# A change to a kernel

A Trainium2 kernel in raw Bass. Each change is traced through the code before it is run; then its result is given, and at the end why.

## The inputs

From the reference program:

~~~python
kernel_name = 'mk_early_fusion_d1_tok_img768_r4_fdeb7d'
~~~

The reference program's inputs, by name, type and shape:

~~~text
x: float32 [64, 1, 224, 224]
txt: float32 [64, 32, 192]
L0_tok_proj_w: float32 [96, 1, 16, 16]
L0_tok_proj_b: float32 [96]
L0_tok_off_w: float32 [512, 1, 16, 16]
L0_tok_off_b: float32 [512]
L0_tok_mod_w: float32 [256, 1, 16, 16]
L0_tok_mod_b: float32 [256]
L0_tok_reg_w: float32 [96, 1, 16, 16]
L0_attn_qkv_w: float32 [576, 192]
L0_attn_qkv_b: float32 [576]
L0_attn_grassman_scale: float32 []
L0_attn_conv_w: float32 [12, 24]
L0_attn_conv_b: float32 [12]
L0_attn_proj_w: float32 [192, 192]
L0_attn_proj_b: float32 [192]
L0_ffn_W1: float32 [768, 192]
L0_ffn_b1: float32 [768]
L0_ffn_W2: float32 [192, 768]
L0_ffn_b2: float32 [192]
L0_ffn_s_gelu: float32 []
L0_ffn_s_out: float32 []
~~~

## The kernel

This version passes the check below. Parts that the changes do not touch are left out, as marked.

~~~python
from contextlib import ExitStack
import concourse.bass as bass
from concourse import mybir
F32 = mybir.dt.float32
BF16 = mybir.dt.bfloat16
ALU = mybir.AluOpType
ACT = mybir.ActivationFunctionType
AX_X = mybir.AxisListType.X
B = 64
IMG = 224
PATCH = 16
GRID = IMG // PATCH
NP = GRID * GRID
NT = 32
N = NP + NT
D = 192
HALF = D // 2
K = PATCH * PATCH
H = 12
HD = D // H
HG = H // 2
C = HG * HD
FF = 768
EPS = 1e-5
T0, T1 = 128, N - 128
PAIRS = B * GRID * GRID // 2 // 128
WIN_R, WIN_C = PATCH + 2, 2 * PATCH + 2
CONV = 3 * K + HALF
NS = 10
NCH = -(-N // NS)
ROWS1 = 64
ONE_ROW = ROWS1 + NS * HG
EXW = NCH * NS * HG + 4
MAGIC = 12582912.0
def view(base, *dims):
    return bass.AP(base.tensor, base.offset, [list(base.ap[0]), *[list(d) for d in dims]])
class Tally:
    def __init__(self, base):
        self.value = base
    def next(self):
        self.value = self.value + 1
        return 1
def in_pairs(eng, steps, body):
    body(0, 0)
    body(0, 1)
    with eng.Fori(1, steps // 2) as i:
        body(i, 0)
        body(i, 1)
    if steps % 2:
        body(steps // 2, 0)
def pipelined(eng, steps, front, back):
    def two_steps(i):
        front(i, 1)
        back(i, 0)
        front(i + 1, 0)
        back(i, 1)
# ... lines 57 to 67 left out
def tokenize(nc, io, tokens, far):
    with ExitStack() as ctx:
        def sb(name, shape, dt=F32):
            return ctx.enter_context(nc.sbuf_tensor("a_" + name, shape, dt))
        def ps(name, shape):
            return ctx.enter_context(nc.psum_tensor("a_" + name, shape, F32))
        def sem(name):
            return ctx.enter_context(nc.semaphore(name))
        def two(make, name, *a):
            return [make(f"{name}{b}", *a) for b in range(2)]
# ... lines 78 to 113 left out
        def _(sp):
# ... lines 115 to 119 left out
            def load(i, b):
                g = 2 * i + b
                sp.wait_ge(conv_done[b][1], i)
                sp.dma_start(patch_t[b][:], io["patches_t"][g]).then_inc(patch_in[b], 16)
                sp.wait_ge(sampled_done[b], i)
                sp.dma_start(window[b][:], io["windows"][g]).then_inc(window_in[b], 16)
                if not (isinstance(i, int) and i == 0):
                    store(g - 2, b, i)
            def store(g, b, done):
                sp.wait_ge(token_done[b], done)
                sp.dma_start(tokens[g], token[b][:]).then_inc(stored[b], 16)
# ... lines 131 to 136 left out
        def _(pool):
            nc.gpsimd.memset(ones3[:], 1.0).then_inc(setup, 1)
# ... lines 139 to 144 left out
            def convolve(i, b):
                g = 2 * i + b
                pe.wait_ge(patch_in[b], 16 * (i + 1))
                for u in range(2):
                    pe.wait_ge(conv_read[u], g)
                    for out, lo, hi in ((off_ps[u], 0, 2 * K), (mod_ps[u], 2 * K, CONV)):
                        nc.tensor.matmul(out[:, 0:hi - lo], ones3[:], bias3[:, lo:hi], start=True, stop=False)
                        for c in range(2):
                            last = nc.tensor.matmul(out[:, 0:hi - lo], patch_t[b][:, c, u, :], conv_w[:, c, lo:hi],
                                                    start=False, stop=c == 1)
                    last.then_inc(conv_done[b][u], 1)
# ... lines 156 to 180 left out
                    def to(kind):
                        return view(hat[b][:, kind, 0, PATCH * u:], [2 * K, 2], [2 * PATCH, PATCH], [1, PATCH])
# ... lines 183 to 197 left out
            def copy_out(i, b):
                act.wait_ge(turned[b], i + 1)
                act.wait_ge(def_done[b], i)
                nc.scalar.activation(sampled_t[b][:], turn_ps[b][:], ACT.Copy).then_inc(turned_out[b], 1)
                act.wait_ge(def_done[b], i + 1)
                nc.scalar.activation(token[b][:, :, HALF:D],
                                     def_ps[b][:, 0:D].rearrange("p (u h) -> p u h", u=2),
                                     ACT.Copy).then_inc(token_done[b], 1)
# ... lines 206 to 226 left out
                def pixels(dx):
                    return view(window[b][:, 1 + dx:], [WIN_C, 3], [WIN_C, PATCH], [1, 2 * PATCH])
                def across(kind):
                    return view(hat[b][:, kind, 1, :], [0, 3], [2 * PATCH, PATCH], [1, 2 * PATCH])
                def rows(tile):
                    return tile[:].rearrange("p f (y x) -> p f y x", y=PATCH)
# ... lines 233 to 257 left out
def resample(nc, io, tokens, far):
    W = IMG + 2
    with ExitStack() as ctx:
        def sb(name, shape, dt=F32):
            return ctx.enter_context(nc.sbuf_tensor("r_" + name, shape, dt))
        def ps(name, shape):
            return ctx.enter_context(nc.psum_tensor("r_" + name, shape, F32))
        def sem(name):
            return ctx.enter_context(nc.semaphore("r_" + name))
        def two(make, name, *a):
            return [make(f"{name}{b}", *a) for b in range(2)]
# ... lines 269 to 369 left out
        def _(act):
            act.wait_ge(flag_done, 4)
            with act.If(act.value_load(flag[0:1, 0:1]) != 0):
                with act.Fori(0, PAIRS) as g:
                    for u in range(2):
                        act.wait_ge(conv_done, 2 * g + u + 1)
                        nc.scalar.activation(mask[:], mod_ps[:, 0:K], ACT.Sigmoid).then_inc(mask_done, 1)
                        nc.scalar.activation(token[:, u, 0:HALF], mod_ps[:, K:K + HALF], ACT.Copy).then_inc(token_done, 1)
                        act.wait_ge(turned, 2 * g + u + 1)
                        nc.scalar.activation(sampled_t[:], turn_ps[:, :, 0:128], ACT.Copy).then_inc(turned_out, 1)
                        act.wait_ge(def_done, 2 * g + u + 1)
                        nc.scalar.activation(token[:, u, HALF:D], def_ps[:, 0:HALF], ACT.Copy).then_inc(token_done, 1)
# ... lines 382 to 397 left out
                        def chained(ins):
                            ins.then_inc(step_done, step.next())
                            dve.wait_ge(step_done, step.value)
# ... lines 401 to 429 left out
def qkv(nc, io, tokens, scratch):
    img = tokens.rearrange("g p (u d) -> (g p u) d", u=2).rearrange("(b n) d -> b n d", n=NP)
    with ExitStack() as ctx:
        def sb(name, shape, dt=F32):
            return ctx.enter_context(nc.sbuf_tensor("b_" + name, shape, dt))
        def ps(name, shape):
            return ctx.enter_context(nc.psum_tensor("b_" + name, shape, F32))
        def sem(name):
            return ctx.enter_context(nc.semaphore("b_" + name))
        def two(make, name, *a):
            return [make(f"{name}{b}", *a) for b in range(2)]
# ... lines 441 to 471 left out
        def _(sp):
            sp.dma_start(w[:], io["qkv_w"]).then_inc(w_in, 16)
            sp.dma_start(ident[:], io["ident"]).then_inc(w_in, 16)
            def load(i, b):
                g = 2 * i + b
                sp.wait_ge(normed_done[b], i)
                sp.dma_start(h[b][:, 0, :], img[g, 0:T0]).then_inc(h_in[b], 16)
                sp.dma_start(h[b][0:NP - T0, 1, :], img[g, T0:NP]).then_inc(h_in[b], 16)
                sp.dma_start(h[b][NP - T0:T1, 1, :], io["txt"][g]).then_inc(h_in[b], 16)
            in_pairs(sp, B, load)
# ... lines 482 to 487 left out
            def store(i, b):
                g = 2 * i + b
                for t in range(2):
                    pool.wait_ge(qk_out[t], g + 1)
                pool.dma_start(scratch["top"][g], qk[b][0:HD, 0, :]).then_inc(top_stored[b], 16)
                pool.wait_ge(v_out[b], 2 * (i + 1))
                pool.dma_start(scratch["v"][g, 0:T0], v[b][:, 0]).then_inc(v_stored[b], 16)
                pool.dma_start(scratch["v"][g, T0:N], v[b][0:T1, 1]).then_inc(v_stored[b], 16)
                pool.wait_ge(gram_out[b], i + 1)
                pool.dma_start(scratch["gram"][g], gram[b][:]).then_inc(gram_stored[b], 16)
                pool.wait_ge(qk_t_out[b], i + 1)
                pool.dma_start(scratch["qk_t"][g], qk_t[b][:]).then_inc(qk_t_stored[b], 16)
# ... lines 500 to 565 left out
            def back(i, b):
                act.wait_ge(qk_used[b], i + 1)
                act.wait_ge(qk_t_stored[b], 16 * i)
                nc.scalar.activation(qk_t[b][:].rearrange("p (a c) n -> p a (c n)", a=2), turn_ps[0:C, :, 0:2 * N],
                                     ACT.Copy).then_inc(qk_t_out[b], 1)
# ... lines 571 to 603 left out
            def back(i, b):
                g = 2 * i + b
                dve.wait_ge(gram_done, g + 1)
                dve.wait_ge(gram_stored[b], 16 * i)
                nc.vector.tensor_copy(gram[b][:], gram_ps[0:C, 0:4 * C].rearrange("p (r c) -> p r c", r=4))\
                  .then_inc(gram_out[b], 1)
            pipelined(dve, B, front, back)
def scratch_tensors(nc):
    def dram(name, shape):
        return nc.dram_tensor("s_" + name, shape, F32, kind="Internal").ap()
    return {
        "top": dram("top", (B, HD, 2 * D)),
        "v": dram("v", (B, N, D)),
        "gram": dram("gram", (B, C, 4, C)),
        "qk_t": dram("qk_t", (B, C, 4, N)),
        "rinv": dram("rinv", (2, B, 2, C, HD)),
        "h2": dram("h2", (B * N, D)),
    }
def factor(nc, scratch):
    with ExitStack() as ctx:
        def sb(name, shape):
            return ctx.enter_context(nc.sbuf_tensor("c_" + name, shape, F32))
        def sem(name):
            return ctx.enter_context(nc.semaphore("c_" + name))
        S = HD * HD
# ... lines 629 to 643 left out
        def at(tile, row, column, rows, columns, by_row=HD, by_column=1):
            return view(tile[:, 0, HD * row + column:], [S, H], [by_row, rows], [by_column, columns])
        @block.sync
        def _(sp):
            for t in range(2):
                part = slice(B * t, B * t + B)
                sp.dma_start(top[part], scratch["top"][:, :, D * t:D * t + D]).then_inc(loaded, 16)
                for h in range(H):
                    f = HD * (h % HG)
                    sp.dma_start(gram[part, h, :].rearrange("b (i d) -> b i d", i=HD),
                                 scratch["gram"][:, f:f + HD, 2 * t + h // HG, f:f + HD]).then_inc(loaded, 16)
            sp.wait_ge(inv_done, 1)
            sp.dma_start(scratch["rinv"].rearrange("t b f c d -> (t b) (f c d)"),
                         out[:].rearrange("p h s -> p (h s)")).then_inc(stored, 16)
            sp.wait_ge(stored, 16)
        @block.gpsimd
        def _(pool):
            nc.gpsimd.memset(low[:], 0.0).then_inc(zeroed, 1)
            nc.gpsimd.memset(low_inv[:], 0.0).then_inc(zeroed, 1)
            pool.wait_ge(zeroed, 2)
            for tile in (low, low_inv):
                nc.gpsimd.memset(view(tile[:, 0, 0:], [S, H], [HD + 1, HD]), 1.0).then_inc(zeroed, 1)
        @block.scalar
        def _(act):
            act.wait_ge(diag_done, 1)
            nc.scalar.activation(root[:], view(gram[:, 0, 0:], [S, H], [HD + 1, HD]), ACT.Sqrt).then_inc(root_done, 1)
# ... lines 670 to 672 left out
            def chained(ins):
                ins.then_inc(step_done, step.next())
                dve.wait_ge(step_done, step.value)
# ... lines 676 to 723 left out
NPAIR = (NCH + 1) // 2
SPLIT = 5
HEAD_AT = 6
def attention_walk(eng, head, dots, mix, norm, turn, weigh, project):
    def pairs(before, at, after, lo, hi):
        def stage(step, p):
            if p < 0:
                if before:
                    step(*before, p + NPAIR)
            elif p < NPAIR:
                step(*at, p)
            elif after:
                step(*after, p - NPAIR)
        for p in range(lo, hi):
# ... lines 738 to 741 left out
            stage(turn, p - 2)
            if p in (HEAD_AT, HEAD_AT + 1) and after:
                head(*after, p - HEAD_AT)
            if p == 3 and before:
                weigh(*before)
            if p == 4 and before:
                project(*before)
    head(0, 0, 0)
# ... lines 750 to 753 left out
    def two_images(i):
        pairs(None, (i, 0), (i, 1), SPLIT, NPAIR)
        pairs((i, 0), (i, 1), None, 0, SPLIT)
        pairs(None, (i, 1), (i + 1, 0), SPLIT, NPAIR)
        pairs((i, 1), (i + 1, 0), None, 0, SPLIT)
# ... lines 759 to 770 left out
def attend(nc, io, tokens, scratch):
    img = tokens.rearrange("g p (u d) -> (g p u) d", u=2).rearrange("(b n) d -> b n d", n=NP)
    h2 = scratch["h2"].rearrange("(b n) d -> b n d", n=N)
    ROWS = NS * H
    NPAD = NCH * NS
    with ExitStack() as ctx:
        def sb(name, shape, dt=F32):
            return ctx.enter_context(nc.sbuf_tensor("d_" + name, shape, dt))
        def ps(name, shape):
            return ctx.enter_context(nc.psum_tensor("d_" + name, shape, F32))
        def sem(name):
            return ctx.enter_context(nc.semaphore("d_" + name))
        def two(make, name, *a):
            return [make(f"{name}{b}", *a) for b in range(2)]
# ... lines 785 to 825 left out
        def upto(g, p):
            value = g * NPAIR + p + 1
            return max(value, 0) if isinstance(value, int) else value
        def in_pair(p):
            return min(2, NCH - 2 * p)
        @block.sync
        def _(sp):
# ... lines 833 to 835 left out
            def load(i, b):
# ... lines 837 to 840 left out
                for t in range(2):
                    sp.dma_start(rinv[b][:, 2 * t:2 * t + 2, :], scratch["rinv"][t, g].rearrange("f c d -> c f d"))\
                      .then_inc(rinv_in[b], 16)
                if isinstance(i, int) and i == 0:
                    sp.wait_ge(setup, 2)
                sp.wait_ge(v32_done[b], i)
                sp.dma_start(v[b][:, 0], scratch["v"][g, 0:T0]).then_inc(v_in[b], 16)
                sp.dma_start(v[b][0:T1, 1], scratch["v"][g, T0:N]).then_inc(v_in[b], 16)
                sp.wait_ge(res_done[b], i)
                if not (isinstance(i, int) and i == 0):
                    store(g - 2, b)
                sp.dma_start(h[b][:, 0, :], img[g, 0:T0]).then_inc(h_in[b], 16)
                sp.dma_start(h[b][0:NP - T0, 1, :], img[g, T0:NP]).then_inc(h_in[b], 16)
                sp.dma_start(h[b][NP - T0:T1, 1, :], io["txt"][g]).then_inc(h_in[b], 16)
            def store(g, b):
                sp.dma_start(h2[g, 0:T0], res[b][:, 0, :]).then_inc(stored[b], 16)
                sp.dma_start(h2[g, T0:N], res[b][0:T1, 1, :]).then_inc(stored[b], 16)
# ... lines 858 to 879 left out
            def head(i, b, part):
                if part == 1:
                    return
                pool.wait_ge(rinv_in[b], 32 * (i + 1))
                pool.wait_ge(on_done[1 - b], i + b)
                nc.gpsimd.tensor_tensor(rinv_block[:], view(rinv[b][:, 0, :], [HD, 4], [0, HG], [1, HD]),
                                        view(head_of[:], [0, 4], [1, HG], [0, HD]), ALU.mult).then_inc(blocks_done[b], 1)
                pool.wait_ge(v_in[b], 32 * (i + 1))
                pool.wait_ge(weighed[b], i)
                pool.sem_inc(fence)
                nc.gpsimd.tensor_copy(view(v32[b][:, 0, 0, :], [4 * HD, H], [3 * HD, 2], [1, HD]),
                                      view(v[b][:, 0, :], [2 * HD, H], [HD, 2], [1, HD])).then_inc(v32_done[b], 1)
            def nothing(*_):
                pass
# ... lines 894 to 926 left out
            def mix(i, b, p):
                g = 2 * i + b
                pe.wait_ge(squared, upto(g, p))
                pe.wait_ge(exp_done, upto(g, p - 2))
                for c in range(in_pair(p)):
                    last = nc.tensor.matmul(mix_ps[p % 2][0:ROWS, N * c:N * c + N], mix_w[0:ONE_ROW + 1, :, :],
                                            square[p % 2][0:ONE_ROW + 1, c, :], start=True, stop=True)
                last.then_inc(mixed, 1)
            def turn(i, b, p):
                g = 2 * i + b
                pe.wait_ge(normed, upto(g, p))
                pe.wait_ge(turned_out, upto(g, p - 2))
                for c in range(in_pair(p)):
                    for t in range(2):
                        at = ROWS * (2 * t + c)
                        last = nc.tensor.transpose(turn_ps[p % 2][:, at:at + ROWS],
                                                   prob[p % 3][:, c, 128 * t:128 * t + 128], ident[0:ROWS, 0:ROWS])
                last.then_inc(turned, 1)
            def weigh(i, b):
                g = 2 * i + b
                pe.wait_ge(turned_out, upto(g, NPAIR - 1))
                pe.wait_ge(v32_done[b], i + 1)
                for x in range(H):
                    pair = x // 2
                    rows, c = 2 * HD * (pair % 3), pair // 3
                    for t, keys in tiles:
                        last = nc.tensor.matmul(out_ps[rows:rows + 2 * HD, N * c:N * c + N], v32[b][0:keys, t, x, :],
                                                prob_t[b][0:keys, t, x, 0:N], start=(x % 2, t) == (0, 0),
                                                stop=(x % 2, t) == (1, 1))
                last.then_inc(weighed[b], 1)
            def project(i, b):
                g = 2 * i + b
                pe.wait_ge(o_t_done, g + 1)
                for n, rows in tiles:
                    for c in range(2):
                        last = nc.tensor.matmul(out_ps[0:rows, D * n:D * n + D], o_t[0:C + 1 - c, c, T0 * n:T0 * n + rows],
                                                out_w[0:C + 1 - c, c, :], start=c == 0, stop=c == 1)
                last.then_inc(projected, 1)
            def nothing(*_):
                pass
# ... lines 967 to 970 left out
            def head(i, b, part):
                if part == 1:
                    return
                act.wait_ge(on_done[b], i + 1)
                nc.scalar.activation(k_on[b][:], k_ps[0:C, 0:2 * N].rearrange("p (c n) -> p c n", c=2),
                                     ACT.Copy).then_inc(k_on_done, 1)
            def dots(i, b, p):
                g = 2 * i + b
                act.wait_ge(dots_done, upto(g, p))
                act.wait_ge(mixed, upto(g, p - 2))
                n = in_pair(p)
                nc.scalar.activation(square[p % 2][0:ONE_ROW, 0:n, :],
                                     dots_ps[p % 2][0:ONE_ROW, 0:n * N].rearrange("p (c n) -> p c n", c=n),
                                     ACT.Square).then_inc(squared, 1)
            def mix(i, b, p):
                g = 2 * i + b
                act.wait_ge(lows_done, upto(g, p))
                act.wait_ge(turned, upto(g, p - 3))
                act.wait_ge(normed, upto(g, p - 2))
                for c in range(in_pair(p)):
                    last = nc.scalar.activation(prob[p % 3][:, c, 0:N], mix_ps[p % 2][0:ROWS, N * c:N * c + N], ACT.Exp,
                                                scale=-1.0, bias=low[p % 2][:, c:c + 1],
                                                accum_out=total[p % 2][:, c:c + 1])
                last.then_inc(exp_done, 1)
            def weigh(i, b):
                g = 2 * i + b
                act.wait_ge(weighed[b], i + 1)
                act.wait_ge(projected, g)
                nc.scalar.activation(o_t[0:C], out_ps[0:C, 0:2 * N].rearrange("p (c n) -> p c n", c=2),
                                     ACT.Copy).then_inc(o_t_done, 1)
            def nothing(*_):
                pass
            attention_walk(act, head, dots, mix, nothing, nothing, weigh, nothing)
        @block.vector
        def _(dve):
            dve.wait_ge(setup, 12)
            dve.wait_ge(const_in, 96)
            nc.vector.tensor_tensor(mix_sum[:], mix_raw[:, 0, :], mix_raw[:, 1, :], ALU.add).then_inc(mix_ready, 1)
            dve.wait_ge(mix_ready, 1)
            nc.vector.tensor_scalar(mix_sum[:], mix_sum[:], mix_scale[:], -1.0, ALU.mult, ALU.mult).then_inc(mix_ready, 1)
            dve.wait_ge(mix_ready, 2)
            nc.vector.tensor_tensor(mix_w[:], view(mix_sum[:], [1, H], [0, NS]), view(mix_here[:], [0, H], [1, NS]),
                                    ALU.mult).then_inc(mix_ready, 1)
            def head(i, b, half):
                dve.wait_ge(on_done[b], i + 1)
                nc.vector.tensor_tensor(view(spread[b][:, half, :], [HG, N], [1, HG]),
                                        view(q_ps[0:C, N * half:N * half + 1], [1, N], [0, HG]),
                                        view(head_of[:], [0, N], [1, HG]), ALU.mult).then_inc(spread_done, 1)
            def mix(i, b, p):
                g = 2 * i + b
                n = in_pair(p)
                dve.wait_ge(mixed, upto(g, p))
                dve.wait_ge(exp_done, upto(g, p - 2))
                nc.vector.tensor_reduce(low[p % 2][:, 0:n], mix_ps[p % 2][0:ROWS, 0:n * N].rearrange(
                    "p (c n) -> p c n", c=n), AX_X, ALU.min).then_inc(lows_done, 1)
            def norm(i, b, p):
                g = 2 * i + b
                n = in_pair(p)
                dve.wait_ge(exp_done, upto(g, p))
                nc.vector.reciprocal(inv[p % 2][:, 0:n], total[p % 2][:, 0:n]).then_inc(inv_done, 1)
                dve.wait_ge(inv_done, upto(g, p))
                for c in range(n):
                    last = nc.vector.tensor_scalar(prob[p % 3][:, c, 0:N], prob[p % 3][:, c, 0:N],
                                                   inv[p % 2][:, c:c + 1], None, ALU.mult)
                last.then_inc(normed, 1)
            def turn(i, b, p):
                g = 2 * i + b
                n = in_pair(p)
                dve.wait_ge(turned, upto(g, p))
                dve.wait_ge(weighed[b], i)
                for t in range(2):
                    last = nc.vector.tensor_copy(view(prob_t[b][:, t, 0, 2 * NS * p:], [NS, n], [NPAD, H], [1, NS]),
                                                 view(turn_ps[p % 2][:, 2 * ROWS * t:], [ROWS, n], [NS, H], [1, NS]))
                last.then_inc(turned_out, 1)
            def project(i, b):
                g = 2 * i + b
                dve.wait_ge(projected, g + 1)
                dve.wait_ge(h_in[b], 48 * (i + 1))
                dve.wait_ge(stored[b], 32 * i)
                for n, rows in tiles:
                    last = nc.vector.tensor_tensor(res[b][0:rows, n, :], out_ps[0:rows, D * n:D * n + D], h[b][0:rows, n, :],
                                                   ALU.add)
                last.then_inc(res_done[b], 1)
            def nothing(*_):
                pass
            attention_walk(dve, head, nothing, mix, norm, turn, nothing, project)
GROUP = 3
STEPS = B * N // (128 * GROUP)
def ffn(nc, io, scratch, out):
    T, FC = 128 * GROUP, FF // 128
    src = scratch["h2"].rearrange("(g p t) d -> g p t d", p=128, t=GROUP)
    dst = out.rearrange("b n d -> (b n) d").rearrange("(g p t) d -> g p t d", p=128, t=GROUP)
    with ExitStack() as ctx:
        def sb(name, shape, dt=F32):
            return ctx.enter_context(nc.sbuf_tensor("e_" + name, shape, dt))
        def ps(name, shape):
            return ctx.enter_context(nc.psum_tensor("e_" + name, shape, F32))
        def sem(name):
            return ctx.enter_context(nc.semaphore("e_" + name))
        def two(make, name, *a):
            return [make(f"{name}{b}", *a) for b in range(2)]
        ident = sb("ident", [128, 128])
        w1 = sb("w1", [C, 2, FF])
        w2 = sb("w2", [128, FC, D])
        w1q = sb("w1q", [C, 2, FF], BF16)
        w2q = sb("w2q", [128, FC, D], BF16)
        b1 = sb("b1", [128, FC])
        b2 = sb("b2", [128, D])
        s_gelu = sb("s_gelu", [128, 1])
        s_out = sb("s_out", [128, 1])
        eps = sb("eps", [128, 1])
        peak = sb("peak", [128, 4])
        peaks = sb("peaks", [128, 4])
        w_scale = sb("w_scale", [128, 2])
        w_inv = sb("w_inv", [128, 2])
        inv_gelu, inv_out, y_scale = sb("inv_gelu", [128, 1]), sb("inv_out", [128, 1]), sb("y_scale", [128, 1])
        h = two(sb, "h", [128, GROUP, D])
        h_again = two(sb, "h_again", [128, GROUP, D])
        bn_out = sb("stats", [128, 2 * GROUP, 6])
        moments = sb("moments", [128, 2 * GROUP, 2])
        std = sb("std", [128, 2 * GROUP])
        rstd = sb("rstd", [128, 2 * GROUP])
        normed = two(sb, "normed", [128, GROUP, D])
        rest = sb("rest", [C, 2, T])
        part = two(sb, "part", [C, 3, 2, T], BF16)
        act = [sb(f"act{k}", [128, T]) for k in range(3)]
        hidden = two(sb, "hidden", [128, FC, T], BF16)
        y = sb("y", [128, GROUP, D])
        res = two(sb, "res", [128, GROUP, D])
        norm_ps = ps("norm_ps", [128, 2, 512])
        hid_ps = [ps(f"hid_ps{k}", [128, 512]) for k in range(3)]
        y_ps = [ps(f"y_ps{t}", [128, 512]) for t in range(GROUP)]
        const_in, setup, w_step, w_peak, w_done = (sem(n) for n in ("const_in", "setup", "w_step", "w_peak", "w_done"))
        h_in, h_again_in, stored = two(sem, "h_in"), two(sem, "h_again_in"), two(sem, "stored")
        stats_done, moments_done, std_done, rstd_done = (sem(n) for n in (
            "stats_done", "moments_done", "std_done", "rstd_done"))
        normed_done, turned, hi_done, rest_done, mid_done, lo_done = (sem(n) for n in (
            "normed_done", "turned", "hi_done", "rest_done", "mid_done", "lo_done"))
        y_done, y_step, res_done = sem("y_done"), sem("y_step"), sem("res_done")
        hid_done, gelu_done, quant_step, int_done = (sem(n) for n in (
            "hid_done", "gelu_done", "quant_step", "int_done"))
        fence = sem("fence")
        block = ctx.enter_context(nc.Block())
        PAIR = STEPS // 2
        def atleast0(value):
            return max(value, 0) if isinstance(value, int) else value
        def walk(eng, stats_of, norm_of, step):
            def nothing(k):
                pass
            def two_steps(i, more):
                step(i, 0, lambda k: norm_of(i, 1, k), (lambda k: stats_of(i + 1, k)) if more else nothing)
                step(i, 1, (lambda k: norm_of(i + 1, 0, k)) if more else nothing, nothing)
            for k in range(3):
                stats_of(0, k)
            for k in range(3):
                norm_of(0, 0, k)
            two_steps(0, True)
            with eng.Fori(1, PAIR - 1) as i:
                two_steps(i, True)
            two_steps(PAIR - 1, False)
        @block.sync
        def _(sp):
            for tile, name in ((w1, "w1"), (w2, "w2"), (ident, "ident"), (b1, "b1"), (b2, "b2"), (s_gelu, "s_gelu"),
                               (s_out, "s_out")):
                sp.dma_start(tile[:], io[name]).then_inc(const_in, 16)
            def stats_of(i, k):
                if k != 0:
                    return
                sp.wait_ge(normed_done, atleast0(2 * i))
                for b in range(2):
                    sp.dma_start(h[b][:], src[2 * i + b]).then_inc(h_in[b], 16)
            def step(i, b, ahead, stats):
                stats(0)
                sp.wait_ge(res_done, atleast0(2 * i + b - 1))
                sp.dma_start(h_again[b][:], src[2 * i + b]).then_inc(h_again_in[b], 16)
            walk(sp, stats_of, lambda *_: None, step)
        @block.gpsimd
        def _(pool):
            nc.gpsimd.memset(eps[:], EPS).then_inc(setup, 1)
            nc.gpsimd.memset(peak[:], 0.0).then_inc(setup, 1)
            pool.wait_ge(w_peak, 4)
            nc.gpsimd.partition_all_reduce(peaks[:], peak[:], 128, bass.bass_isa.ReduceOp.absmax).then_inc(setup, 1)
            def store(i, b):
                pool.wait_ge(res_done, 2 * i + b + 1)
                pool.dma_start(dst[2 * i + b], res[b][:]).then_inc(stored[b], 16)
            in_pairs(pool, STEPS, store)
            for b in range(2):
                pool.wait_ge(stored[b], 16 * STEPS // 2)
        @block.tensor
        def _(pe):
            pe.wait_ge(const_in, 112)
            pe.wait_ge(w_done, 2)
            def norm_of(i, b, k):
                if k != 0:
                    return
                g = 2 * i + b
                pe.wait_ge(normed_done, g + 1)
                pe.wait_ge(rest_done, g)
                for c in range(2):
                    for t in range(GROUP):
                        last = nc.tensor.transpose(norm_ps[0:C, c, 128 * t:128 * t + 128],
                                                   normed[b][:, t, C * c:C * c + C], ident[:])
                last.then_inc(turned, 1)
            def layer1(i, b, f):
                g = 2 * i + b
                pe.wait_ge(gelu_done, atleast0(FC * g + f - 2))
                for r in range(3):
                    for c in range(2):
                        last = nc.tensor.matmul(hid_ps[f % 3][:, 0:T], w1q[:, c, 128 * f:128 * f + 128],
                                                part[b][:, r, c, :], start=(r, c) == (0, 0), stop=(r, c) == (2, 1))
                last.then_inc(hid_done, 1)
            def layer2(g, b, t):
                if t == 0:
                    pe.wait_ge(int_done, FC * (g + 1))
                    pe.wait_ge(y_step, 4 * g)
                for f in range(FC):
                    last = nc.tensor.matmul(y_ps[t][:, 0:D], hidden[b][:, f, 128 * t:128 * t + 128], w2q[:, f, :],
                                            start=f == 0, stop=f == FC - 1)
                if t == GROUP - 1:
                    last.then_inc(y_done, 1)
            def step(i, b, ahead, stats):
                g = 2 * i + b
                first = isinstance(g, int) and g == 0
                pe.wait_ge(lo_done, g + 1)
                pe.wait_ge(mid_done, g + 1)
                for f in range(FC):
                    layer1(i, b, f)
                    if f == 0:
                        ahead(0)
                    if 2 <= f < 2 + GROUP and not first:
                        layer2(g - 1, 1 - b, f - 2)
            walk(pe, lambda *_: None, norm_of, step)
            for t in range(GROUP):
                layer2(STEPS - 1, 1, t)
        @block.scalar
        def _(act_eng):
            act_eng.wait_ge(setup, 1)
            act_eng.wait_ge(const_in, 112)
            act_eng.wait_ge(w_done, 2)
            def stats_of(i, k):
                if k != 1:
                    return
                act_eng.wait_ge(moments_done, 2 * GROUP * (i + 1))
                act_eng.wait_ge(rstd_done, i)
                nc.scalar.activation(std[:], moments[:, :, 1], ACT.Sqrt, bias=eps[:]).then_inc(std_done, 1)
            def norm_of(i, b, k):
                g = 2 * i + b
                if k == 1:
                    act_eng.wait_ge(turned, g + 1)
                    act_eng.wait_ge(hid_done, atleast0(FC * (g - 1)))
                    nc.scalar.activation(part[b][:, 0], norm_ps[0:C, :, 0:T], ACT.Copy).then_inc(hi_done, 1)
                if k == 2:
                    act_eng.wait_ge(rest_done, g + 1)
                    nc.scalar.activation(part[b][:, 1], rest[:], ACT.Copy).then_inc(mid_done, 1)
            def integers(g, b, f):
                act_eng.wait_ge(quant_step, 2 * (FC * g + f) + 2)
                act_eng.wait_ge(y_done, atleast0(g - 1))
                nc.scalar.activation(hidden[b][:, f, :], act[f % 3][:], ACT.Copy, bias=-MAGIC).then_inc(int_done, 1)
            def step(i, b, ahead, stats):
                g = 2 * i + b
                first = isinstance(g, int) and g == 0
                for f in range(FC):
                    act_eng.wait_ge(hid_done, FC * g + f + 1)
                    act_eng.wait_ge(int_done, atleast0(FC * g + f - 2))
                    nc.scalar.activation(act[f % 3][:], hid_ps[f % 3][:, 0:T], ACT.Gelu, scale=w_scale[:, 0:1],
                                         bias=b1[:, f:f + 1]).then_inc(gelu_done, 1)
                    if f >= 2:
                        integers(g, b, f - 2)
                    elif not first:
                        integers(g - 1, 1 - b, f + FC - 2)
                    if f in (1, 2):
                        ahead(f)
                    if f == 4:
                        stats(1)
            walk(act_eng, stats_of, norm_of, step)
            for f in (FC - 2, FC - 1):
                integers(STEPS - 1, 1, f)
        @block.vector
        def _(dve):
            dve.wait_ge(const_in, 112)
            dve.wait_ge(setup, 2)
            for n, (w, rows) in enumerate(((w1, C), (w2, 128))):
                flat = w[:].rearrange("p a b -> p (a b)")
                for m, op in enumerate((ALU.max, ALU.min)):
                    nc.vector.tensor_reduce(peak[0:rows, 2 * n + m:2 * n + m + 1], flat, AX_X, op).then_inc(w_peak, 1)
            dve.wait_ge(setup, 3)
            step = Tally(0)
            def chained(ins):
                ins.then_inc(w_step, step.next())
                dve.wait_ge(w_step, step.value)
            chained(nc.vector.tensor_tensor(w_scale[:], view(peaks[:], [2, 2]), view(peaks[:, 1:2], [2, 2]), ALU.max))
            chained(nc.vector.tensor_scalar(w_scale[:], w_scale[:], 1.0 / 127.0, None, ALU.mult))
            chained(nc.vector.reciprocal(w_inv[:], w_scale[:]))
            chained(nc.vector.reciprocal(inv_gelu[:], s_gelu[:]))
            chained(nc.vector.reciprocal(inv_out[:], s_out[:]))
            chained(nc.vector.tensor_tensor(y_scale[:], s_gelu[:], w_scale[:, 1:2], ALU.mult))
            for n, (w, q, rows) in enumerate(((w1, w1q, C), (w2, w2q, 128))):
                chained(nc.vector.tensor_scalar(w[:], w[:], w_inv[0:rows, n:n + 1], 127.0, ALU.mult, ALU.min))
                chained(nc.vector.tensor_scalar(w[:], w[:], -127.0, MAGIC, ALU.max, ALU.add))
                nc.vector.tensor_scalar(q[:], w[:], -MAGIC, None, ALU.add).then_inc(w_done, 1)
            def stats_of(i, k):
                if k == 2:
                    dve.wait_ge(std_done, i + 1)
                    dve.wait_ge(normed_done, 2 * i)
                    nc.vector.reciprocal(rstd[:], std[:]).then_inc(rstd_done, 1)
                if k != 0:
                    return
                for b in range(2):
                    dve.wait_ge(h_in[b], 16 * (i + 1))
                dve.wait_ge(moments_done, 2 * GROUP * i)
                for t in range(2 * GROUP):
                    last = nc.vector.bn_stats(bn_out[:, t, :], h[t // GROUP][:, t % GROUP, :])
                last.then_inc(stats_done, 1)
                dve.wait_ge(stats_done, i + 1)
                dve.wait_ge(std_done, i)
                dve.wait_ge(normed_done, 2 * i)
                dve.sem_inc(fence)
                for t in range(2 * GROUP):
                    nc.vector.bn_aggr(moments[:, t, :], bn_out[:, t, :]).then_inc(moments_done, 1)
            def norm_of(i, b, k):
                g = 2 * i + b
                if k == 0:
                    dve.wait_ge(rstd_done, i + 1)
                    dve.wait_ge(moments_done, 2 * GROUP * (i + 1))
                    dve.wait_ge(turned, atleast0(g - 1))
                    for t in range(GROUP):
                        at = GROUP * b + t
                        last = nc.vector.tensor_scalar(normed[b][:, t, :], h[b][:, t, :], moments[:, at, 0:1],
                                                       rstd[:, at:at + 1], ALU.subtract, ALU.mult)
                    last.then_inc(normed_done, 1)
                if k == 1:
                    dve.wait_ge(hi_done, g + 1)
                    dve.wait_ge(mid_done, g)
                    dve.wait_ge(lo_done, g)
                    nc.vector.tensor_tensor(rest[:], norm_ps[0:C, :, 0:T], part[b][:, 0], ALU.subtract)\
                      .then_inc(rest_done, 1)
                if k == 2:
                    dve.wait_ge(rest_done, g + 1)
                    dve.wait_ge(mid_done, g + 1)
                    nc.vector.tensor_tensor(part[b][:, 2], rest[:], part[b][:, 1], ALU.subtract).then_inc(lo_done, 1)
            def output(g, b, i, k):
                if k == 0:
                    dve.wait_ge(y_done, g + 1)
                    dve.wait_ge(res_done, g)
                    for t in range(GROUP):
                        last = nc.vector.scalar_tensor_tensor(out=y[:, t, :], in0=y_ps[t][:, 0:D], scalar=y_scale[:],
                                                              in1=b2[:], op0=ALU.mult, op1=ALU.add)
                    last.then_inc(y_step, 1)
                    return
                dve.wait_ge(y_step, 4 * g + k)
                if k == 1:
                    nc.vector.tensor_scalar(y[:], y[:], inv_out[:], 127.0, ALU.mult, ALU.min).then_inc(y_step, 1)
                if k == 2:
                    nc.vector.tensor_scalar(y[:], y[:], -128.0, MAGIC, ALU.max, ALU.add).then_inc(y_step, 1)
                if k == 3:
                    nc.vector.tensor_scalar(y[:], y[:], -MAGIC, s_out[:], ALU.add, ALU.mult).then_inc(y_step, 1)
                if k == 4:
                    dve.wait_ge(h_again_in[b], 16 * (i + 1))
                    dve.wait_ge(stored[b], 16 * i)
                    nc.vector.tensor_tensor(res[b][:], y[:], h_again[b][:], ALU.add).then_inc(res_done, 1)
            def step(i, b, ahead, stats):
                g = 2 * i + b
                first = isinstance(g, int) and g == 0
                ahead(0)
                for f in range(FC):
                    a = act[f % 3]
                    dve.wait_ge(gelu_done, FC * g + f + 1)
                    nc.vector.tensor_scalar(a[:], a[:], inv_gelu[:], 127.0, ALU.mult, ALU.min).then_inc(quant_step, 1)
                    if f == 1:
                        ahead(1)
                    if f == 3:
                        ahead(2)
                    if f == 2:
                        stats(0)
                    if f == FC - 1 and not first:
                        output(g - 1, 1 - b, i + b - 1, 0)
                    dve.wait_ge(quant_step, 2 * (FC * g + f) + 1)
                    nc.vector.tensor_scalar(a[:], a[:], -128.0, MAGIC, ALU.max, ALU.add).then_inc(quant_step, 1)
                if not first:
                    for k in range(1, 5):
                        output(g - 1, 1 - b, i + b - 1, k)
                stats(2)
            walk(dve, stats_of, norm_of, step)
            for k in range(5):
                output(STEPS - 1, 1, PAIR - 1, k)
def clear_semaphores(nc, numbers):
    with nc.Block() as block:
        @block.gpsimd
        def _(pool):
            pool.sem_clear(numbers)
def build(nc, io, out):
    tokens = nc.dram_tensor("s_tokens", (PAIRS, 128, 2 * D), F32, kind="Internal").ap()
    scratch = scratch_tensors(nc)
    with nc.sbuf_tensor("far", [128, 2], F32) as far:
        used = tokenize(nc, io, tokens, far)
        resample(nc, io, tokens, far)
    clear_semaphores(nc, used)
    qkv(nc, io, tokens, scratch)
    factor(nc, scratch)
    attend(nc, io, tokens, scratch)
    ffn(nc, io, scratch, out)
def laid_out(x, txt, L0_tok_proj_w, L0_tok_proj_b, L0_tok_off_w, L0_tok_off_b, L0_tok_mod_w, L0_tok_mod_b,
             L0_tok_reg_w, L0_attn_qkv_w, L0_attn_qkv_b, L0_attn_grassman_scale, L0_attn_conv_w, L0_attn_conv_b,
             L0_attn_proj_w, L0_attn_proj_b, L0_ffn_W1, L0_ffn_b1, L0_ffn_W2, L0_ffn_b2, L0_ffn_s_gelu,
             L0_ffn_s_out):
    import numpy as np
    x = np.asarray(x)
    f = x.dtype
    padded = np.zeros((B, IMG + 2, IMG + 2), f)
    padded[:, 1:-1, 1:-1] = x[:, 0]
    windows = np.empty((B, GRID, GRID // 2, WIN_R, WIN_C), f)
    for r in range(GRID):
        for c in range(GRID // 2):
            windows[:, r, c] = padded[:, PATCH * r:PATCH * r + WIN_R, 2 * PATCH * c:2 * PATCH * c + WIN_C]
    patches = x.reshape(B, GRID, PATCH, GRID // 2, 2, PATCH).transpose(0, 1, 3, 2, 5, 4)
    patches = patches.reshape(PAIRS, 128, 2, 128, 2).transpose(0, 3, 2, 4, 1)
    unit = np.arange(PAIRS * 128).reshape(PAIRS, 128, 1)
    side = np.arange(2)
    corners = np.empty((PAIRS, 128, 2, 3), f)
    corners[..., 0] = unit // (GRID // 2) % GRID * PATCH
    corners[..., 1] = unit % (GRID // 2) * 2 * PATCH + side * PATCH
    corners[..., 2] = unit // (GRID * GRID // 2) * (IMG + 2) ** 2
    in_patch = np.empty((128, 2, K), f)
    in_patch[:, 0], in_patch[:, 1] = np.arange(K) // PATCH, np.arange(K) % PATCH
    off_w, off_b = np.asarray(L0_tok_off_w).reshape(K, 2, K), np.asarray(L0_tok_off_b).reshape(K, 2)
    conv_w = np.concatenate([off_w[:, 0], off_w[:, 1], np.asarray(L0_tok_mod_w).reshape(K, K),
                             np.asarray(L0_tok_proj_w).reshape(HALF, K)])
    conv_b = np.concatenate([off_b[:, 0], off_b[:, 1], np.asarray(L0_tok_mod_b), np.asarray(L0_tok_proj_b)])
    def chunks(w, rows):
        w = np.asarray(w)
        return w.T.reshape(-1, rows, w.shape[0]).transpose(1, 0, 2)
    def with_bias(w, b):
        out = np.zeros((C + 1, 2, w.shape[0]), f)
        out[:C] = chunks(w, C)
        out[C, 0] = b
        return out
    mix_w, mix_b = np.asarray(L0_attn_conv_w), np.asarray(L0_attn_conv_b)
    mix = np.zeros((128, 2, H), f)
    mix_scale = np.ones((128, 1), f)
    mix_here = np.zeros((128, NS), f)
    for half in range(2):
        for n in range(NS):
            for c in range(HG):
                row = ROWS1 * half + n * HG + c
                mix[row, 0] = mix_w[:, HG * half + c]
                mix[row, 1] = mix_w[:, H + HG * half + c]
                mix_scale[row] = L0_attn_grassman_scale
                mix_here[row, n] = 1
    mix[ONE_ROW, 0] = mix_b
    mix_here[ONE_ROW] = 1
    head_of = np.zeros((C, HG), f)
    head_of[np.arange(C), np.arange(C) // HD] = 1
    rep = lambda a, n: np.ascontiguousarray(np.broadcast_to(np.asarray(a), (128, n)))
    return {
        "windows": windows.reshape(PAIRS, 128, WIN_R * WIN_C),
        "patches_t": patches,
        "conv_w": chunks(conv_w, 128),
        "conv_b": conv_b[None],
        "padded": padded.reshape(-1, 1),
        "corners": corners,
        "in_patch": in_patch,
        "reg_w": chunks(np.asarray(L0_tok_reg_w).reshape(HALF, K), 128),
        "ident": np.eye(128, dtype=f),
        "txt": np.asarray(txt),
        "qkv_w": with_bias(L0_attn_qkv_w, L0_attn_qkv_b),
        "out_w": with_bias(L0_attn_proj_w, L0_attn_proj_b),
        "mix": mix,
        "mix_scale": mix_scale,
        "mix_here": mix_here,
        "head_of": head_of,
        "w1": chunks(L0_ffn_W1, C),
        "b1": np.asarray(L0_ffn_b1).reshape(FF // 128, 128).T,
        "w2": chunks(L0_ffn_W2, 128),
        "b2": rep(L0_ffn_b2, D),
        "s_gelu": rep(L0_ffn_s_gelu, 1),
        "s_out": rep(L0_ffn_s_out, 1),
    }
def kernel(**inputs):
    import numpy as np
    import concourse.bacc as bacc
    from concourse.bass_utils import run_bass_kernel_spmd
    nc = bacc.Bacc("TRN2", target_bir_lowering=False, num_devices=1)
    arrays = {name: np.ascontiguousarray(a) for name, a in laid_out(**inputs).items()}
    io = {name: nc.dram_tensor(name, a.shape, mybir.dt.from_np(a.dtype), kind="ExternalInput").ap()
          for name, a in arrays.items()}
    out = nc.dram_tensor("out", (B, N, D), F32, kind="ExternalOutput").ap()
    build(nc, io, out)
    r = run_bass_kernel_spmd(nc, [arrays], core_ids=[0])
    return r.results[0]["out"]
~~~

## The check

Each version is built for the chip and then run in the instruction-level simulator with its race detector on. The run must end, and the outputs must be finite and agree with the reference within bounds. A version can fail by a data race, a semaphore race, a deadlock, NaN or inf, wrong values, a read of memory that it has not written, or a refusal by the build. The simulator fills memory that was never written with NaN and refuses most reads of bytes that still belong to an earlier tile. The race detector takes semaphore waits and drains, with what follows from them, as order. Queue order serves between TensorE's matmuls and transposes, except in the row-tile case below; on another engine it does not order a compute instruction's write after an earlier compute instruction's read, whatever the distance. It also counts as data races, when nothing orders them, two engines on one PSUM bank and 32-partition quadrant, reads included; two matmuls from different row tiles of one tiling mode into one bank and quadrant; and two Pool instructions in which different Q7 cores both read or both write the same 16 partitions, the cores being counted from each operand's start partition. A wait on an engine's compute instruction covers its earlier compute instructions. Most reads of SBUF or PSUM bytes last written under another tensor's name are refused, padding included.

## Change 1, to the kernel above

~~~diff
--- before.py
+++ after.py
@@ -1182,7 +1182,7 @@
             def layer2(g, b, t):
                 if t == 0:
                     pe.wait_ge(int_done, FC * (g + 1))
-                    pe.wait_ge(y_step, 4 * g)
+                    pe.wait_ge(y_step, atleast0(4 * g - 3))
                 for f in range(FC):
                     last = nc.tensor.matmul(y_ps[t][:, 0:D], hidden[b][:, f, 128 * t:128 * t + 128], w2q[:, f, :],
                                             start=f == 0, stop=f == FC - 1)
@@ -1330,7 +1330,7 @@
                     nc.vector.tensor_tensor(res[b][:], y[:], h_again[b][:], ALU.add).then_inc(res_done, 1)
             def step(i, b, ahead, stats):
                 g = 2 * i + b
-                first = isinstance(g, int) and g == 0
+                early = isinstance(g, int) and g < 2
                 ahead(0)
                 for f in range(FC):
                     a = act[f % 3]
@@ -1342,17 +1342,15 @@
                         ahead(2)
                     if f == 2:
                         stats(0)
-                    if f == FC - 1 and not first:
-                        output(g - 1, 1 - b, i + b - 1, 0)
+                    if f < 5 and not early:
+                        output(g - 2, b, i - 1, f)
                     dve.wait_ge(quant_step, 2 * (FC * g + f) + 1)
                     nc.vector.tensor_scalar(a[:], a[:], -128.0, MAGIC, ALU.max, ALU.add).then_inc(quant_step, 1)
-                if not first:
-                    for k in range(1, 5):
-                        output(g - 1, 1 - b, i + b - 1, k)
                 stats(2)
             walk(dve, stats_of, norm_of, step)
-            for k in range(5):
-                output(STEPS - 1, 1, PAIR - 1, k)
+            for b in range(2):
+                for k in range(5):
+                    output(STEPS - 2 + b, b, PAIR - 1, k)
 def clear_semaphores(nc, numbers):
     with nc.Block() as block:
         @block.gpsimd
~~~

### Trace

1. Hunks in order.
   - `layer2`: the PE threshold on `y_step` moves from `4 * g` to `atleast0(4 * g - 3)`. It touches the PSUM tiles `y_ps[0..2]`.
   - `step` on the Vector engine: `first` becomes `early`, true for Python integers below 2.
   - The loop body: `output(g - 1, 1 - b, i + b - 1, 0)` at f = 5 becomes `output(g - 2, b, i - 1, f)` for f = 0..4, placed between the two quantising instructions. It touches `y`, `y_ps`, `res`, `h_again`, `y_step`, `res_done`, `stored` and `h_again_in`.
   - The trailing loop over k = 1..4 goes.
   - The tail: five calls for the last group become ten, for STEPS - 2 and STEPS - 1.

2. Constants. N = 228, so STEPS = 64 * 228 / 384 = 38 and PAIR = 19. FC = 768 / 128 = 6, so f runs 0..5 and `f < 5` gives k = 0..4 exactly once. In the `Fori` i is 1..17, so g starts at 2 and the symbolic g is rightly never early. Steps 2..37 emit groups 0..35 and the tail emits 36 and 37. Each group is produced once, in ascending order.

3. Does the new PE threshold still protect `y_ps`? Per group, k = 0, 1, 2, 3 each add one to `y_step`, and k = 4 adds to `res_done`. Group g-1 adds its k = 0 increment as number 4(g-1)+1 = 4g-3. That increment sits on `last` of the three `scalar_tensor_tensor` reads of `y_ps[t]`, and a wait on it covers the earlier two. For g = 0 the value is `atleast0(-3)` = 0 and no earlier reader exists. For g = 1 it is 1, and for g = 37 it is 145 = 4 * 36 + 1. In the `Fori` the argument is g-1, so i = 1, b = 0 gives 4 * 1 - 3 = 1, never negative. The later k = 1..3 touch only `y` in SBUF, so PE need not wait for them.

4. Could an increment other than the intended one reach 4g-3? All `y_step` increments come from the Vector engine. k = 1, 2, 3 wait for 4g'+k, and k = 0 of the next group waits `res_done >= g'+1`, which k = 4 of the previous group raises after waiting 4g'+4. The chain is totally ordered by waits, so each value has one source.

5. Read side: `dve.wait_ge(y_done, g + 1)` inside `output` now has g' = g-2, hence y_done >= g-1. `layer2(g-2)` raises it in PE step g-1 at f = 4. The next writer of the bank, `layer2(g-1)`, waits `y_step >= 4(g-1)-3` = 4g'+1, which is the end of this very read. PE and Vector therefore alternate on each `y_ps` bank, and no PSUM conflict arises.

6. Is there a cycle at the new place? In Vector step g at f = 0, the engine waits for PE step g-1 up to f = 4.
   - That PE step needs `layer1` (gelu counts of group g-1), `int_done >= 6(g-1)` for `layer2(g-2)`, and `y_step >= 4(g-2)-3`, which is output(g-3, 0).
   - output(g-3, 0) was issued in Vector step g-1 at f = 0, behind only `gelu_done >= 6(g-1)+1`.
   - That gelu needs PE `layer1` f = 0 of step g-1, issued before `layer2` at f = 2.
   - The integers of g-2 need `quant_step` values finished in Vector step g-2, and ACT issues its last two at f = 0 and 1 of step g-1.
   - PE's `ahead(0)` of step g-1 needs `normed_done >= g+1` and `rest_done >= g`, both from Vector step g-1 or earlier.

   Every edge points backwards.

7. First trips. Vector steps 0 and 1 emit no output. PE step 1 runs `layer2(0)` on threshold 0, so y_done becomes 1. Vector step 2, f = 0: output(0, 0) passes y_done >= 1 and y_step becomes 1. PE step 2, f = 2: `layer2(1)` passes y_step >= 1. A middle trip, g = 20: Vector takes group 18 with y_done >= 19, and PE then runs `layer2(19)` on 73 = 4 * 18 + 1. The order holds.

8. The sync queue is the next suspect, since `res_done` now rises a step later. In step g it waits `res_done >= g-1`, which is the end of output(g-2), now in Vector step g at f = 4. Vector step 2i at f = 2 runs `stats(0)`, which waits on `h_in[b] >= 16 * (i + 2)`. Those loads are issued in sync step (i, 0) by `stats(0)`, before that step's `res_done` wait. The preceding wait, of sync step (i-1, 1), is `res_done >= 2i-2`, reached at Vector step 2i-1, f = 4. At i = 1 that is 0. The loads also need `normed_done >= 2i+2`, raised by `ahead(0)` at the start of step 2i. No stall is circular.

9. `h_again` and `res`. output(g-2) at k = 4 waits `h_again_in[b] >= 16 * i`, that is i loads on buffer b, the last for group 2(i-1)+b = g-2. Sync issued it after `res_done >= g-3`, done in Vector step g-2. The buffer is refilled for group g only after `res_done >= g-1`, so the read is over. `stored[b] >= 16 * (i - 1)` covers group g-4, the former content of `res[b]`; at i = 1 it is 0. The Pool `store` follows `res_done` in order and is untouched.

10. `y` itself: k = 0 waits `res_done >= g'`, so the k = 4 read of the previous group is complete before the overwrite. Between k and k+1 now stand two quantising instructions on `act`, with their own `quant_step` and `gelu_done` waits, and at f = 1..3 also `ahead` and `stats(0)`. None of these touches `y`, `res` or `y_ps`, and each dependent step keeps its explicit `y_step` wait. The Trainium skill warns that Vector queue order does not make a read-after-write safe; the waits carry that here.

11. Waits that went with the removed block were only those inside `output`, and they all move with it. `hidden[b]` is guarded by ACT's `y_done >= g-1`, and `act[f % 3]` by `int_done`. Neither relied on the old position.

12. Tail. output(36, 0, 18) waits y_done >= 37, given by PE step 37, and 16 * 19 on `h_again_in[0]`, whose load needs `res_done >= 35`. PE's `layer2(37)` then needs y_step >= 145, raised by the first tail call, and `int_done >= 228` from ACT's last two integers, which need y_done >= 36. output(37, 1, 18) needs y_done >= 38, and its `h_again` load needs `res_done >= 36`, reached in step 37. Pool ends on 16 * 38 / 2 = 304 = 16 * 19 stores per buffer, which matches.

13. Operands are unchanged in kind, and the arithmetic per group is identical. The riskiest new access is the earlier write of `y_ps` by `layer2`. It is closed by `pe.wait_ge(y_step, atleast0(4 * g - 3))`, matched with the increment on the last k = 0 read. No fault was found, so the forecast is a pass.

Verdict before the run: it passes the check (chance of passing: 95 in 100).

### Result

The version passed the check.

## Why change 1 passed

A near version deadlocked:

~~~text
DeadlockException: Deadlock detected!
simulate(): machine quiescent with 18 timeline(s) still parked — deadlock:
  Core 0: DVE waits for ACT, ACT waits for PE, PE waits for DVE.
  The program has branches, so an instruction said to be still to come may never run.
  Core 0: DVE is stuck at I-7134 (TensorScalarPtr, kernel.py:1338): e_gelu_done (Sem130) is 15 and must be >= 16. ACT I-6594 (Activation, kernel.py:1235) adds 1 on each pass of its loop, and ACT is stuck in that loop at I-6648; 23 more instructions would add to it.
  Core 0: ACT is stuck at I-6648 (EventSemaphore, just before kernel.py:1235): e_hid_done (Sem131) is 15 and must be >= 16. PE I-6159 (Matmult, kernel.py:
~~~

From that version to this one:

~~~diff
--- before.py
+++ after.py
@@ -1183,5 +1183,5 @@
                 if t == 0:
                     pe.wait_ge(int_done, FC * (g + 1))
-                    pe.wait_ge(y_step, 4 * g)
+                    pe.wait_ge(y_step, atleast0(4 * g - 3))
                 for f in range(FC):
                     last = nc.tensor.matmul(y_ps[t][:, 0:D], hidden[b][:, f, 128 * t:128 * t + 128], w2q[:, f, :],
~~~

The place most easily broken is PE's wait before it overwrites `y_ps`. Output of a group now starts one step later and is spread one stage per `f`. In step g = 2, PE issues `layer1` for f = 0, 1, 2 and then `layer2(1, ...)`, before `layer1` for f = 3. The passing line `pe.wait_ge(y_step, atleast0(4 * g - 3))` asks for 1, which output(0) stage 0 gives at Vector f = 0, behind `gelu_done` 13 and `y_done` 1, both of which come from work that PE issues before this wait. That increment follows the last read of `y_ps`; stages 1 to 3 touch no PSUM.

The near version keeps `4 * g`, so it asks for 4. The fourth increment is stage 3, placed at f = 3 after `dve.wait_ge(gelu_done, FC * g + f + 1)`, which is 16. The message shows `e_gelu_done` at 15 and needing 16, and ACT's `e_hid_done` at 15 and needing 16: 6 * 2 + 3 = 15 is exactly PE halted after `layer1` f = 2. The PE entry is cut off, but the header says that PE waits for DVE, and between `layer1` f = 2 and f = 3 only the `y_step` wait needs DVE; by the code the count there is 3. The deciding rule is from the code: a wait must not need an increment that lies behind work issued after that wait on its own engine.

On a chip. No chip run of this version is shown, and a pass in the simulator leaves that open.

The trace in hindsight. Steps 3, 6 and 7 decided it: the threshold 4g-3 matches the stage 0 increment, and that increment depends, on PE, only on work issued before the wait: `layer1` f = 0 of the same step and the `layer2` of the group before. The recount agrees: g = 1 gives 1, g = 20's PE step gives 73, g = 37 gives 145, and 64 * 228 / 384 is 38. The words "behind only" in step 6 leave out the `y_done >= g-2` wait inside output(g-3, 0), which an earlier PE step meets. The pass settles, for the simulator, the doubts over the later `res_done`, the `h_again` refills and the tail. The trace did not try the old threshold against the new placement, which the near run shows to deadlock. The feed-forward part is printed in full, so no step rested on left-out lines.

To carry over. When stages of a consumer are delayed and spread over a loop, recompute each producer's wait on their counter: it should ask for the last stage that reads the buffer, and that stage must not depend on work the producer issues after the wait.
